# A change to a kernel

A Trainium2 kernel in raw Bass. Each change is traced through the code before it is run; then its result is given, and at the end why.

## The inputs

The reference program's inputs, by name, type and shape:

~~~text
L0_attn_x: float32 [32, 512, 256]
L0_attn_ln1_w: float32 [256]
L0_attn_ln1_b: float32 [256]
L0_attn_ln2_w: float32 [256]
L0_attn_ln2_b: float32 [256]
L0_attn_q_w: float32 [256, 256]
L0_attn_q_b: float32 [256]
L0_attn_k_w: float32 [256, 256]
L0_attn_k_b: float32 [256]
L0_attn_v_w: float32 [256, 256]
L0_attn_v_b: float32 [256]
L0_attn_o_w: float32 [256, 256]
L0_attn_o_b: float32 [256]
L0_attn_in_proj_w: float32 [256, 1024]
L0_attn_conv_w: float32 [512, 4]
L0_attn_conv_b: float32 [512]
L0_attn_x_proj_w: float32 [512, 48]
L0_attn_dt_w: float32 [16, 512]
L0_attn_dt_b: float32 [512]
L0_attn_A_log: float32 [512, 16]
L0_attn_D_param: float32 [512]
L0_attn_ssm_out_w: float32 [512, 256]
L0_attn_mix_weight: float32 [256]
L0_attn_ffn_w1: float32 [256, 1024]
L0_attn_ffn_b1: float32 [1024]
L0_attn_ffn_w2: float32 [1024, 256]
L0_attn_ffn_b2: float32 [256]
L0_ffn_base_w: float32 [256, 256]
L0_ffn_base_b: float32 [256]
L0_ffn_lora_A: float32 [8, 256, 16]
L0_ffn_lora_B: float32 [8, 16, 256]
L0_ffn_router_w: float32 [8, 256]
L0_ffn_router_b: float32 [8]
L0_c: float32 [32, 256]
L0_wmod: float32 [256, 1536]
~~~

## The kernel

This version passes the check below. Parts that the changes do not touch are left out, as marked.

~~~python
from contextlib import ExitStack
import concourse.bass as bass
from concourse import mybir
ALU = mybir.AluOpType
ACT = mybir.ActivationFunctionType
F32 = mybir.dt.float32
BF16 = mybir.dt.bfloat16
AX_X = mybir.AxisListType.X
B, L, D = 32, 512, 256
P = 128
TB = L // P
KT = D // P
H, HD = 16, 16
G = 4
NG = H // G
DI = 2 * D
J = DI // P
N = 16
R = 16
K_CONV = 4
FF = 4 * D
FT = FF // P
E, LR = 8, 16
EPS = 1e-5
LORA_SCALE = 2.0
JP = 2
UNITS = N * J // JP
SCANS = UNITS * JP
PASSES = J // JP
PASS = SCANS // PASSES
BANKS = 4
DECAYS = 2
DECAY_BANK = [e % DECAYS for e in range(SCANS)]
if DECAYS == 3:
    DECAY_BANK[-1] = 1
RING = 8
BC_SLOTS = 4
POOL_C = [e for e in range(SCANS) if e // JP % 4 == 3 or e % (4 * JP) == 2 * JP - 1]
DVE_C = [e for e in range(SCANS) if e not in POOL_C]
Q_PART = [0, 0, 1, 1, 2, 0]
K_PART = [0, 1, 0, 1, 0, 2]
TERMS = len(Q_PART)
QK_LOADS = 7
QK_SET = [0, 1, 2, 1]
QK_ROWS = TERMS * HD
MASKED = -1e30
HEADS = [1, 1, 2, 4]
STS = sum(G // n for n in HEADS)
class Signal:
    def __init__(self, sem, per):
        self.sem, self.per = sem, per
class Batch:
    def __init__(self, reg, off):
        self.reg, self.off = reg, off
    @property
    def index(self):
        return self.off if self.reg is None else self.reg * 2 + self.off
    def next(self, n=1):
        return Batch(self.reg, self.off + n)
    def at(self, signal, n=None):
        n = signal.per if n is None else n
        fixed = self.off * signal.per + n
        return fixed if self.reg is None else self.reg * (2 * signal.per) + fixed
    def wait(self, engine, signal, n=None):
        engine.wait_ge(signal.sem, self.at(signal, n))
    def wait_last(self, engine, signal, n=None):
        n = signal.per if n is None else n
        if self.reg is None and self.off == 0:
            return
        engine.wait_ge(signal.sem, self.next(-1).at(signal, n))
class Bank:
    def __init__(self):
        self.last = None
    def fill(self, pe, b, freed_by, n, needs=None):
        if self.last is not None:
            before, signal, count = self.last
            if needs is None or signal is not needs[0] or before.off > b.off:
                before.wait(pe, signal, count)
                if needs is not None and signal is needs[0]:
                    needs = None
            elif before.off == b.off:
                needs = signal, max(count, needs[1])
        if needs is not None:
            b.wait(pe, *needs)
        self.last = b, freed_by, n
    def into_loop(self, reg):
        b, signal, n = self.last
        self.last = Batch(reg, b.off), signal, n
        self.entry = b.off, signal, n
    def out_of_loop(self, turns):
        b, signal, n = self.last
        assert self.entry == (b.off - 2, signal, n)
        self.last = Batch(None, b.off + turns - 2), signal, n
def adaln_block(nc: bass.Bass, d, out):
    ctx = ExitStack()
    with ctx:
        def sb(name, shape, dt=F32):
            return ctx.enter_context(nc.sbuf_tensor(name, shape, dt))
        def pb(name):
            return ctx.enter_context(nc.psum_tensor(name, [P, 512], F32))
        def sem(name):
            return ctx.enter_context(nc.semaphore(name))
        def sig(name, per):
            return Signal(sem(name), per)
        def dram(name, shape, dt=F32):
            return nc.dram_tensor(name, shape, dt).ap()
# ... lines 107 to 127 left out
        A = sb("A", [P, J, N])
# ... lines 129 to 154 left out
        qkf = dbc
        vt = sb("vt", [P, TB, H, HD + 1])
        qk_parts = [qkp, ht[:].rearrange("p t f -> p (t f)").bitcast(BF16)[:, 0:3 * L].rearrange("p (c t) -> p c t", c=3)]
        def stats_tiles(name):
            return (sb(name + "_st", [P, TB, 6]), sb(name + "_mv", [P, TB, 2]), sb(name + "_rs", [P, TB]),
                    sb(name + "_nm", [P, TB]))
        lns = [stats_tiles(f"ln{n}") for n in range(4)]
        REGION = 12544
        region = sb("region", [P, REGION])
        at = [0]
        def view(words, dt=F32):
            v = region[:, at[0]:at[0] + words]
            at[0] += words
            assert at[0] <= REGION
            return v if dt == F32 else v.bitcast(dt)
        Qs, Ks = [], []
        for s in range(3):
            Qs.append(view(G * L // 2, BF16).rearrange("p (h t) -> p h t", h=G))
            Ks.append(view(G * L // 2, BF16).rearrange("p (h t) -> p h t", h=G))
        probs = [view(G * n).rearrange("p (h t) -> p h t", h=G) for n in (L, L - P)]
        shared = at[0]
        oT = view(L)
        otok = view(TB * D).rearrange("p (t f) -> p t f", t=TB)
        aoT = view(KT * L).rearrange("p (k t) -> p k t", k=KT)
        at[0] = shared
        h2T = view(KT * L).rearrange("p (k t) -> p k t", k=KT)
        xr = view(TB * D).rearrange("p (t f) -> p t f", t=TB)
        mod_g = view(3 * D).rearrange("p (a f) -> p a f", a=3)
        def gT(b):
            return scan_in[:, b.off % 2].rearrange("p a j t -> p (a j) t")
        def ygT(b):
            return dts[:, b.off % 2]
        def nrm(b):
            return us[:, b.off % 2, 0:2].rearrange("p a (t f) -> p (a t) f", f=D)
        def ax(b):
            return us[:, b.off % 2, 2].rearrange("p (t f) -> p t f", t=TB)
        def axT(b):
            return us[:, b.off % 2, 3]
        at[0] = 0
        c_raw = view(D)
# ... lines 195 to 219 left out
        pM = [pb(f"pM{m}") for m in range(BANKS)]
# ... lines 221 to 236 left out
        xt_ps, xt_ok = sig("xt_ps", KT), sig("xt_ok", KT)
        qk_ps, qk_hi, qk_f, qk_r = sig("qk_ps", 4), sig("qk_hi", 4), sig("qk_f", 4), sig("qk_r", 4)
        qk_mid, qk_lo, qk_out = sig("qk_mid", 4), sig("qk_lo", 4), [sig(f"qk_out{n}", 32) for n in range(2)]
        v_ps, v_ok = sig("v_ps", 2), sig("v_ok", 2)
        xs_ps, xs_a, xs_c, xc_ok = sig("xs_ps", J), sig("xs_a", J), sig("xs_c", 3 * J), sig("xc_ok", 1)
        xp_ps, xp_ok, bc_out = sig("xp_ps", 1), sig("xp_ok", 1), sig("bc_out", 16 * PASSES)
# ... lines 243 to 248 left out
        def product_after(e):
            return (pp_ok, POOL_C.index(e) + 1) if e in POOL_C else (p_ok, DVE_C.index(e) + 1)
        def decay_read_after(e):
            return (s_ok, e + 1) if e in POOL_C else product_after(e)
# ... lines 253 to 265 left out
        n3, h3_ps, h3_ok = sig("n3", TB), sig("h3_ps", KT), sig("h3_ok", KT)
        rt_ps, rt_c, ex_ok = sig("rt_ps", 1), sig("rt_c", 5), sig("ex_ok", 1)
        rk_ok, kp_ok, wk_ok, es_ok, ew_ok = (sig("rk_ok", 1), sig("kp_ok", 1), sig("wk_ok", 1), sig("es_ok", 2),
                                             sig("ew_ok", 1))
        la_ps, ax_ok, axt_ps, axt_ok = sig("la_ps", 1), sig("ax_ok", 1), sig("axt_ps", 1), sig("axt_ok", 1)
        xb_ok = sig("xb_ok", 1)
        x2_half, o_half = sem("x2_half"), sem("o_half")
        out_ps, o_sum, o_gb, o_fin, out_done = (sig("out_ps", 2), sig("o_sum", 2), sig("o_gb", 1),
                                                sig("o_fin", 1), sig("out_done", 16))
        def scores_after(g, kb, h):
            return g * STS + sum(G // n for n in HEADS[:kb]) + h // HEADS[kb] + 1
        block = ctx.enter_context(nc.Block())
        def drive(eng, order, step, banks=()):
            def turn(b, first, last):
                for name, shift in order:
                    if not (first and shift < 0 or last and shift > 0):
                        step(name, b.next(shift))
            for name, shift in order:
                if shift > 0:
                    step(name, Batch(None, 0))
            for n in range(B):
                turn(Batch(None, n), n == 0, n == B - 1)
            for name, shift in order:
                if shift < 0:
                    step(name, Batch(None, B - 1))
        def router_parts():
            parts = pM[bank_of("route")][:, 0:4 * TB * E].rearrange("p (c t e) -> p c t e", t=TB, e=E)
            return parts[:, 0], parts[:, 1], parts[:, 2], parts[:, 3]
        def parity(b):
            return b.off % 2
        def is_last(b):
            return b.index == B - 1
        def half_of(tile, n):
            return tile[:, 2 * n:2 * n + 2]
        def half_row(ap):
            return ap.unsqueeze(1).broadcast_to([P, 2, D])
        @block.sync
        def _(sp):
            n_loads = {}
            def load(dst, src, landed):
                n_loads[landed.name] = n_loads.get(landed.name, 0) + 1
                sp.dma_start(dst, src).then_inc(landed, 16)
# ... lines 308 to 337 left out
                    load(ln2[:, n], d["ln2_" + w].rearrange("(j p) -> p j", p=P), w_late)
                load(f1_b[:], d["ffn_b1"].rearrange("(j p) -> p j", p=P), w_late)
                for k in range(KT):
                    load(w_la[:, k, :].rearrange("p (e r) -> p e r", e=E),
                         d["lora_A"][:, k * P:(k + 1) * P, :].rearrange("e p r -> p e r"), w_late)
            assert n_loads == {"w_first": FIRST_LOADS, "w_loaded": N_LOADS - ACT_LOADS, "w_late": LATE_LOADS}, n_loads
            sp.wait_ge(ones_stored, 16)
            sp.wait_ge(dve_c, DVE_SETUP)
            for s in range(3):
                sp.dma_start(Ks[s][QK_ROWS:QK_ROWS + 2], ones_d).then_inc(ones_in, 16)
            sp.dma_start(mod_cols.rearrange("b p c -> p b c"), mod_t).then_inc(cols_stored, 16)
            def bc_row(b, k, row):
                slot = k % BC_SLOTS
                before, last = (b, k - BC_SLOTS) if k >= BC_SLOTS else (b.next(-1), k - BC_SLOTS + UNITS)
                if before.reg is not None or before.off >= 0:
                    if row == 0:
                        before.wait(sp, b_ok, last + 1)
                    else:
                        if (JP * last in POOL_C) != (JP * last + JP - 1 in POOL_C):
                            before.wait(sp, *product_after(JP * last))
                        before.wait(sp, *product_after(JP * last + JP - 1))
                sp.dma_start(bc[:, slot, row], bc_d[b.index, k // N, row * N + k % N].partition_broadcast(P))\
                  .then_inc(bc_in[row][slot], 16)
            def step(name, b):
                if name[:2] in ("rb", "rc"):
                    bc_row(b, int(name[2:]), int(name[1] == "c"))
                elif name == "load" and b.reg is None and b.off == 0:
                    pass
                elif name == "load":
# ... lines 367 to 373 left out
                elif name[:2] == "qk":
                    n = int(name[2])
                    b.wait(sp, qk_lo, n + 1)
                    sp.dma_start(qk_d[b.index, n // 2, :, (n % 2) * P:(n % 2 + 1) * P].rearrange("c p t -> p c t"),
                                 qk_parts[n % 2][:]).then_inc(qk_out[n % 2].sem, 16)
                elif name == "xp":
                    b.wait(sp, xp_ok)
                    sp.dma_start(bc_d[b.index, 0], dbc[R:R + 2 * N, :]).then_inc(bc_out.sem, 16)
                    b.wait_last(sp, t_ps, STS)
                    sp.dma_start(bc_d[b.index, 1], dbc[R:R + 2 * N, :]).then_inc(bc_out.sem, 16)
                elif name[:2] == "ld":
                    g = int(name[2])
# ... lines 386 to 392 left out
                    else:
                        b.wait_last(sp, t_ps, (4 if g == 1 else 3) * STS)
                    q_src, k_src = (qk_d[b.index, op, :, g * G * HD:(g + 1) * G * HD]
                                    .rearrange("c (r h) t -> r c (h t)", h=G) for op in range(2))
# ... lines 397 to 403 left out
                    if g == 0:
                        b.wait(sp, bc_out)
                    sp.dma_start(Ks[s][2 * pair:3 * pair], k_src[:, 0:3:2]).then_inc(qks_in[s].sem, 16)
                elif name[:2] == "mt":
# ... lines 408 to 417 left out
                elif name == "xr":
                    sp.wait_ge(built, CLEARED)
                    b.wait_last(sp, o_fin)
                    b.wait(sp, so_ps)
                    sp.dma_start(xr, d["x"][b.index].rearrange("(t p) f -> p t f", p=P)).then_inc(xr_in.sem, 16)
                    for a, col in ((0, 2), (1, 5), (2, 6)):
                        sp.dma_start(mod_g[:, a], mod_rows[b.index, col * D:(col + 1) * D].partition_broadcast(P))\
                          .then_inc(modg_in.sem, 16)
                    if b.reg is None and b.off == 0:
                        sp.wait_ge(cols_stored, 16)
                    sp.dma_start(mod_f[:], mod_cols[b.index]).then_inc(modf_in.sem, 16)
                elif name == "put":
                    b.wait(sp, o_fin)
                    sp.dma_start(out[b.index].rearrange("(t p) f -> p t f", p=P), nrm(b)).then_inc(out_done.sem, 16)
            drive(sp, ORDER["SP"], step)
            sp.wait_ge(out_done.sem, 16 * B)
            sp.wait_ge(hres_out.sem, 16 * B)
            for n in range(2):
                sp.wait_ge(qk_out[n].sem, 32 * B)
            sp.wait_ge(bc_out.sem, 16 * PASSES * B)
        @block.gpsimd
        def _(pool):
            count = [0]
            def link(ins):
                count[0] += 1
                ins.then_inc(pool_c, 1)
                pool.wait_ge(pool_c, count[0])
            for tile, value in ((c_raw, 0.0), (rt_raw, 0.0), (w_xp[:], 0.0), (w_dt[:], 0.0)):
                nc.gpsimd.memset(tile, value).then_inc(built, 1)
            nc.gpsimd.memset(eps4[:], EPS).then_inc(built, 1)
            nc.gpsimd.memset(mhalf4[:], -0.5).then_inc(built, 1)
            nc.gpsimd.memset(mone4[:], -1.0).then_inc(built, 1)
            nc.gpsimd.memset(vt[:], 1.0).then_inc(built, 1)
            nc.gpsimd.memset(ones_b, 1.0).then_inc(built, 1)
            link(nc.gpsimd.memset(ident[:], 0.0))
            nc.gpsimd.affine_select(out=ident[:], in_=ident[:], compare_op=ALU.not_equal, fill=1.0,
# ... lines 454 to 457 left out
            def rstd(b, n):
                _, mvt, rst, nmt = lns[n]
                b.wait(pool, mv[n])
                nc.gpsimd.tensor_tensor(rst[:], mvt[:, :, 1], eps4[:], ALU.add).then_inc(ve[n].sem, 1)
                nc.gpsimd.tensor_tensor(nmt[:], mvt[:, :, 0], mone4[:], ALU.mult).then_inc(nm[n].sem, 1)
                b.wait(pool, ve[n])
                nc.gpsimd.tensor_tensor(rst[:], rst[:], mhalf4[:], ALU.pow).then_inc(rs[n].sem, 1)
                b.wait(pool, rs[n])
                b.wait(pool, nm[n], 1)
                nc.gpsimd.tensor_tensor(nmt[:], nmt[:], rst[:], ALU.mult).then_inc(nm[n].sem, 1)
            def row(ap):
                return ap.unsqueeze(1).broadcast_to([P, TB, D])
            def row_in(b, k, row):
                return Signal(bc_in[row][k % BC_SLOTS], 16 * UNITS // BC_SLOTS), 16 * (k // BC_SLOTS + 1)
            def times_c(b, e):
                slot = state[:, e % RING]
                b.wait(pool, s_ok, e + 1)
                b.wait(pool, *row_in(b, e // JP, 1))
                nc.gpsimd.tensor_tensor(slot, slot, bc[:, e // JP % BC_SLOTS, 1, :], ALU.mult).then_inc(pp_ok.sem, 1)
            def fill_states(b, k):
                e, at_ = k * JP, k * JP % RING
                if e >= RING:
                    b.wait(pool, y_ok, e + JP - RING)
                else:
                    b.wait_last(pool, y_ok, SCANS + e + JP - RING)
                if k % N == 0:
                    b.wait(pool, u_ok, k // N + 1)
                b.wait(pool, *row_in(b, k, 0))
                nc.gpsimd.tensor_tensor(state[:, at_:at_ + JP], us[:, parity(b), k // N * JP:(k // N + 1) * JP, :],
                                        bc[:, k % BC_SLOTS, 0, :].unsqueeze(1).broadcast_to([P, JP, L]),
                                        ALU.mult).then_inc(b_ok.sem, 1)
            def step(name, b):
# ... lines 490 to 493 left out
                elif name == "l0s":
                    rstd(b, 0)
                elif name == "l0a":
                    b.wait(pool, n0)
                    b.wait(pool, moda_in)
                    b.wait_last(pool, qk_out[1])
                    nc.gpsimd.tensor_tensor(ht[:], xt[:], row(mod_a[:, 1, :]), ALU.mult).then_inc(h_made.sem, 1)
                elif name == "l0b":
                    b.wait(pool, h_made, 1)
                    nc.gpsimd.tensor_tensor(ht[:], ht[:], row(mod_a[:, 0, :]), ALU.add).then_inc(h_made.sem, 1)
                elif name == "l0c":
                    b.wait(pool, h_made, 2)
                    if b.off == 0:
                        pool.wait_ge(dve_c, OB_READY)
                    nc.gpsimd.tensor_tensor(xt[:], ht[:], row(ob_row[:]), ALU.add).then_inc(h_made.sem, 1)
                elif name == "l1s":
                    rstd(b, 1)
                elif name[:2] == "qr":
                    n = int(name[2])
                    b.wait(pool, qk_f, n + 1)
                    nc.gpsimd.tensor_tensor(qkf[:], qkf[:], qk_parts[n % 2][:, 0], ALU.subtract).then_inc(qk_r.sem, 1)
                elif name[:2] == "ql":
                    n = int(name[2])
                    b.wait(pool, qk_mid, n + 1)
                    nc.gpsimd.tensor_tensor(qk_parts[n % 2][:, 2], qkf[:], qk_parts[n % 2][:, 1], ALU.subtract)\
                      .then_inc(qk_lo.sem, 1)
                elif name in ("u0", "u1"):
                    par = parity(b)
                    half = slice(int(name[1]) * J // 2, (int(name[1]) + 1) * J // 2)
                    b.wait(pool, dt_ok, int(name[1]) + 1)
                    nc.gpsimd.tensor_tensor(us[:, par, half], dts[:, par, half], xc[:, half], ALU.mult)\
                      .then_inc(u_ok.sem, 1)
                elif name == "l2s":
                    rstd(b, 2)
                elif name == "f1_0":
                    b.wait(pool, n2)
                    nc.gpsimd.tensor_tensor(x1[:], x1[:], row(f2b_row[:]), ALU.add).then_inc(x1b.sem, 1)
                elif name == "x2" and is_last(b):
                    pass
                elif name == "x2":
                    b.wait(pool, r_ok)
                    b.wait(pool, modg_in)
                    b.wait(pool, xr_in)
                    nc.gpsimd.tensor_tensor(nrm(b), x1[:], row(mod_g[:, 0, :]), ALU.mult).then_inc(x2_ok.sem, 1)
                elif name == "x2b" and is_last(b):
                    pass
                elif name == "x2b":
                    b.wait(pool, x2_ok, 1)
                    nc.gpsimd.tensor_tensor(xr, xr, nrm(b), ALU.add).then_inc(x2_ok.sem, 1)
                elif name == "l3s":
                    rstd(b, 3)
                elif name == "xb":
                    b.wait(pool, n3)
                    nc.gpsimd.tensor_tensor(xr, xr, row(mod_g[:, 2, :]), ALU.add).then_inc(xb_ok.sem, 1)
                elif name == "gb" and is_last(b):
                    pass
                elif name == "gb":
                    b.wait(pool, o_sum)
                    nc.gpsimd.tensor_tensor(nrm(b), nrm(b), row(mod_g[:, 1, :]), ALU.mult).then_inc(o_gb.sem, 1)
                elif name == "put" and is_last(b):
                    pass
                elif name == "put":
                    b.wait(pool, o_gb)
                    b.wait(pool, xb_ok)
                    nc.gpsimd.tensor_tensor(nrm(b), nrm(b), xr, ALU.add).then_inc(o_fin.sem, 1)
            pool.wait_ge(built, BUILT)
            drive(pool, ORDER["POOL"], step)
        @block.scalar
        def _(act):
            n_loads = [0]
            def load(dst, src):
                n_loads[0] += 1
                act.dma_start(dst, src).then_inc(w_loaded, 16)
            act.wait_ge(c_in, 16)
            act.activation(c_raw, c_raw, ACT.Silu).then_inc(act_c, 1)
            act.wait_ge(built, CLEARED)
            def normalise(b, n, dst, src, sig_):
                rst, nmt = lns[n][2:]
                b.wait(act, nm[n])
                for t in range(TB):
                    act.activation(dst[:, t, :], src[:, t, :], ACT.Identity, scale=rst[:, t:t + 1],
                                   bias=nmt[:, t:t + 1]).then_inc(sig_.sem, 1)
            act.dma_start(alpha, d["mix_weight"].partition_broadcast(P)).then_inc(alpha_in, 16)
# ... lines 577 to 594 left out
            assert n_loads[0] == ACT_LOADS, n_loads[0]
            Batch(None, 0).wait(act, h_made)
            normalise(Batch(None, 0), 1, ht, ht, n1)
            act.wait_ge(w_loaded, 16 * N_LOADS)
            act.activation(A[:], A[:], ACT.Exp).then_inc(act_c, 1)
            act.wait_ge(act_c, 3)
            act.activation(A[:], A[:], ACT.Copy, scale=-1.0).then_inc(act_c, 1)
            act.wait_ge(built, BUILT)
            act.wait_ge(act_c, 4)
            def decay(b, e):
                k = e // JP
                j, n = k // N * JP + e % JP, k % N
                if e % PASS == 0:
                    b.wait(act, dt_ok, e // PASS + 1)
                scanned = (DECAY_BANK + DECAY_BANK[:e])[::-1].index(DECAY_BANK[e])
                if scanned < e:
                    b.wait(act, *decay_read_after(e - 1 - scanned))
                else:
                    b.wait_last(act, *decay_read_after(SCANS + e - 1 - scanned))
                act.activation(pD[DECAY_BANK[e]][:], dts[:, parity(b), j], ACT.Exp,
                               scale=A[:, j, n:n + 1]).then_inc(a_ok.sem, 1)
            def step(name, b):
# ... lines 617 to 629 left out
                elif name == "ud":
                    b.wait(act, u_ok)
                    for j in range(J):
                        act.activation(xc[:, j], xc[:, j], ACT.Copy, scale=D_par[:, j:j + 1]).then_inc(xd_ok.sem, 1)
                elif name[:2] == "xt":
                    k = int(name[2])
                    b.wait(act, xt_ps, k + 1)
                    if k == 0:
                        b.wait_last(act, z_ps)
                        b.wait_last(act, xs_ps)
                        b.wait_last(act, v_ps)
                    act.activation(xnT[:, k], pM[bank_of(name)][:], ACT.Identity, scale=ln1[:, 0, k:k + 1],
                                   bias=ln1[:, 1, k:k + 1]).then_inc(xt_ok.sem, 1)
                elif name[:2] == "qk":
                    n = int(name[2])
                    b.wait(act, qk_ps, n + 1)
                    if n >= 2:
                        b.wait(act, qk_out[n % 2], 16)
                    else:
                        b.wait_last(act, qk_out[n % 2])
                    act.activation(qk_parts[n % 2][:, 0], pM[bank_of(name)][:], ACT.Identity,
                                   bias=qkv_b[:, n // 2, n % 2:n % 2 + 1]).then_inc(qk_hi.sem, 1)
                    if n:
                        b.wait(act, qk_lo, n)
                    else:
                        b.wait_last(act, dt_ps)
                        b.wait_last(act, bc_out)
                    act.activation(qkf[:], pM[bank_of(name)][:], ACT.Identity,
                                   bias=qkv_b[:, n // 2, n % 2:n % 2 + 1]).then_inc(qk_f.sem, 1)
                elif name[:2] == "qm":
                    n = int(name[2])
                    b.wait(act, qk_r, n + 1)
                    act.activation(qk_parts[n % 2][:, 1], qkf[:], ACT.Copy).then_inc(qk_mid.sem, 1)
                elif name[0] == "v":
                    n = int(name[1])
                    b.wait(act, v_ps, n + 1)
                    b.wait_last(act, pv_ok)
                    act.activation(vt[:, 2 * n:2 * n + 2, :, 0:HD],
                                   pM[bank_of(name)][:].rearrange("p (t h r) -> p t h r", t=2, h=H),
                                   ACT.Copy).then_inc(v_ok.sem, 1)
                elif name[:3] in ("xs0", "xs1", "xs2", "xs3"):
                    j = int(name[2])
                    b.wait(act, xs_ps, j + 1)
                    b.wait_last(act, d_done, j // JP + 1)
                    act.activation(xc[:, j], pM[bank_of(name)][:], ACT.Identity, scale=conv_w[:, j, K_CONV - 1:K_CONV],
                                   bias=conv_b[:, j:j + 1]).then_inc(xs_a.sem, 1)
                elif name == "xsilu":
                    b.wait(act, xs_c)
                    act.activation(xc[:], xc[:], ACT.Silu).then_inc(xc_ok.sem, 1)
                elif name == "xp":
                    b.wait(act, xp_ps)
                    b.wait(act, qk_lo)
                    act.activation(dbc[:], pM[bank_of(name)][:], ACT.Copy).then_inc(xp_ok.sem, 1)
                elif name[:2] == "dt":
                    j = int(name[2])
                    b.wait(act, dt_ps, j + 1)
                    if not (b.reg is None and b.off < 2):
                        b.next(-2).wait(act, out_done)
                    act.activation(dts[:, parity(b), j], pM[bank_of(name)][:], ACT.Identity, bias=dt_b[:, j:j + 1])\
                       .then_inc(dt_x.sem, 1)
                elif name == "sp2":
                    for jp in range(PASSES):
                        dt = dts[:, parity(b), jp * JP:(jp + 1) * JP]
                        b.wait(act, dt_x, (jp + 1) * JP)
                        act.activation(dt, dt, ACT.Softplus).then_inc(dt_ok.sem, 1)
                elif name in ("z0", "z1", "z2", "z3"):
                    n = int(name[1])
                    b.wait(act, z_ps, n + 1)
                    b.wait_last(act, yt_ps)
                    act.activation(zs[:, n], pM[bank_of(name)][:], ACT.Copy).then_inc(z_raw.sem, 1)
                elif name == "zsilu":
                    b.wait(act, z_raw)
# ... lines 702 to 714 left out
                elif name[:2] == "mt":
# ... lines 716 to 719 left out
                    else:
                        b.wait_last(act, mrow_in)
                    act.activation(mrow[:, 0], pM[bank_of(name)][0:16, 0:P], ACT.Copy, scale=-1.0).then_inc(mr_ok.sem, 1)
                elif name[:2] == "oe":
                    g = int(name[2])
# ... lines 725 to 728 left out
                    b.wait(act, pv_ok, (g + 1) * TB)
                    act.activation(oT, pM[bank_of(f"pv{g}_0")][:], ACT.Copy).then_inc(o_ev.sem, 1)
                elif name[:2] == "ot":
                    k = int(name[2])
# ... lines 733 to 735 left out
                elif name[:2] == "yt":
                    j = int(name[2])
                    b.wait(act, yt_ps, j + 1)
                    b.wait_last(act, so_ps)
                    act.activation(ygT(b)[:, j], pM[bank_of(name)][:], ACT.Copy).then_inc(yt_ok.sem, 1)
                elif name[:3] == "h2t":
                    k = int(name[3])
# ... lines 743 to 757 left out
                elif name[:3] == "h3t":
                    k = int(name[3])
                    b.wait(act, h3_ps, k + 1)
                    b.wait(act, modf_in)
                    act.activation(h2T[:, k], pM[bank_of(name)][:], ACT.Identity, scale=mod_f[:, KT + k:KT + k + 1],
                                   bias=mod_f[:, k:k + 1]).then_inc(h3_ok.sem, 1)
                elif name == "route2":
                    b.wait(act, rk_ok)
                    b.wait(act, kp_ok)
                    act.activation(ew[:], router_parts()[2], ACT.Exp).then_inc(ex_ok.sem, 1)
                elif name in ("out0", "out1") and is_last(b):
                    pass
                elif name in ("out0", "out1"):
                    n = int(name[3])
                    b.wait(act, out_ps, n + 1)
                    act.activation(nrm(b)[:, 2 * n:2 * n + 2], pM[bank_of(name)][:].rearrange("p (t f) -> p t f", t=2),
                                   ACT.Copy).then_inc(o_sum.sem, 1)
                elif name == "axt":
                    b.wait(act, axt_ps)
                    act.activation(axT(b), pM[bank_of(name)][:], ACT.Copy).then_inc(axt_ok.sem, 1)
            drive(act, ORDER["ACT"], step)
        @block.tensor
        def _(pe):
            pe.wait_ge(built, BUILT)
            pe.wait_ge(act_c, 1)
            n_pe = [0]
            def done(ins, read_by):
                n_pe[0] += 1
                ins.then_inc(pe_c, 1)
                pe.wait_ge(dve_c, read_by)
            for k in range(KT):
                t = pe.transpose(pM[0][:, k * P:(k + 1) * P], c_raw[:, k * P:(k + 1) * P], ident[:])
            done(t, 1)
# ... lines 791 to 812 left out
            def next_bank(name, b, freed_by, n, needs=None):
                banks[bank_of(name)].fill(pe, b, freed_by, n, needs)
                return pM[bank_of(name)]
            def y_part(t, jj):
                at_ = t % 2 * JP * P + jj * P
                return pY[t // 2][:, at_:at_ + P]
            def skip_part(b, jp):
                b.wait(pe, xd_ok)
                if jp:
                    b.wait(pe, gated, jp * TB // 2)
                else:
                    b.wait_last(pe, gated)
                for t in range(TB):
                    for jj in range(JP):
                        ins = pe.matmul(y_part(t, jj), xc[:, jp * JP + jj, t * P:(t + 1) * P], ident[:],
                                        is_transpose=True, start=(t % 2 == 0 and jj == 0), stop=False,
                                        skip_group_check=True)
                ins.then_inc(d_done.sem, 1)
            def add(b, e):
                b.wait(pe, *product_after(e))
                for t in range(TB):
                    ins = pe.matmul(y_part(t, e % JP), state[:, e % RING, t * P:(t + 1) * P],
                                    ident[:], is_transpose=True, start=False,
                                    stop=(e % PASS >= PASS - JP), skip_group_check=True)
                ins.then_inc(y_ok.sem, 1)
            def turned(name, src, sig_, b, freed_by, n, needs=None):
                ps = next_bank(name, b, freed_by, n, needs)
                for t in range(TB):
                    ins = pe.transpose(ps[:, t * P:(t + 1) * P], src(t), ident[:])
                ins.then_inc(sig_.sem, 1)
# ... lines 843 to 855 left out
            def step(name, b):
# ... lines 857 to 862 left out
                elif name[:2] == "xt":
                    k = int(name[2])
                    b.wait(pe, n1)
                    turned(name, lambda t: ht[:, t, k * P:(k + 1) * P], xt_ps, b, xt_ok, k + 1)
                elif name[:2] == "qk":
                    n = int(name[2])
                    ps = next_bank(name, b, qk_f, n + 1, (xt_ok, KT))
                    for k in range(KT):
                        ins = pe.matmul(ps[:], w_qkv[:, n // 2, k, (n % 2) * P:(n % 2 + 1) * P], xnT[:, k],
                                        start=(k == 0), stop=(k == KT - 1))
                    ins.then_inc(qk_ps.sem, 1)
                elif name[0] == "v":
                    n = int(name[1])
                    ps = next_bank(name, b, v_ok, n + 1)
                    for t in range(2):
                        for k in range(KT):
                            ins = pe.matmul(ps[:, t * D:(t + 1) * D], xnT[:, k, (2 * n + t) * P:(2 * n + t + 1) * P],
                                            w_qkv[:, 2, k, :], start=(k == 0), stop=(k == KT - 1))
                    ins.then_inc(v_ps.sem, 1)
                elif name in ("xs0", "xs1", "xs2", "xs3"):
                    j = int(name[2])
                    ps = next_bank(name, b, xs_c, 3 * j + 3)
                    for k in range(KT):
                        ins = pe.matmul(ps[:], w_in[:, k, j * P:(j + 1) * P], xnT[:, k],
                                        start=(k == 0), stop=(k == KT - 1))
                    ins.then_inc(xs_ps.sem, 1)
                elif name == "xp":
                    b.wait(pe, xc_ok)
                    ps = next_bank(name, b, xp_ok, 1)
                    for j in range(J):
                        ins = pe.matmul(ps[:], w_xp[:, j, :], xc[:, j], start=(j == 0), stop=(j == J - 1))
                    ins.then_inc(xp_ps.sem, 1)
                elif name[:2] == "dt":
                    j = int(name[2])
# ... lines 897 to 900 left out
                elif name in ("z0", "z1", "z2", "z3"):
                    n = int(name[1])
                    ps = next_bank(name, b, z_raw, n + 1, (xt_ok, KT))
                    for k in range(KT):
                        ins = pe.matmul(ps[:], xnT[:, k, n * P:(n + 1) * P], w_in[:, k, DI:2 * DI],
# ... lines 906 to 1008 left out
                elif name == "axt":
                    turned(name, lambda t: ax(b)[:, t, :], axt_ps, b, axt_ok, 1, (ax_ok, 1))
                elif name in ("out0", "out1"):
                    n = int(name[3])
                    ps = next_bank(name, b, o_sum, n + 1, (axt_ok, 1))
                    for t in range(2):
                        tok = slice((2 * n + t) * P, (2 * n + t + 1) * P)
                        for k in range(KT):
                            pe.matmul(ps[:, t * D:(t + 1) * D], h2T[:, k, tok], w_base[:, k, :],
                                      start=(k == 0), stop=False)
                        ins = pe.matmul(ps[:, t * D:(t + 1) * D], axT(b)[:, tok], w_lb[:], start=False, stop=True)
                    ins.then_inc(out_ps.sem, 1)
            drive(pe, ORDER["PE"], step, banks)
        @block.vector
        def _(dve):
            count = [0]
            def link(ins):
                count[0] += 1
                ins.then_inc(dve_c, 1)
                dve.wait_ge(dve_c, count[0])
            v = nc.vector
            dve.wait_ge(built, BUILT)
            dve.wait_ge(pe_c, 1)
            link(v.tensor_copy(cT, pM[0][:].rearrange("p (k b) -> p k b", b=P)[:, 0:KT, 0:B]))
            def stats(b, n, src):
                st, mvt = lns[n][:2]
                for t in range(TB):
                    v.bn_stats(st[:, t, :], src[:, t, :]).then_inc(bn[n].sem, 1)
                b.wait(dve, bn[n])
                v.memset(held[:], 0.0)
                for t in range(TB):
                    v.bn_aggr(mvt[:, t, :], st[:, t, :]).then_inc(mv[n].sem, 1)
# ... lines 1041 to 1089 left out
            def scan(b, e):
                b.wait(dve, a_ok, e + 1)
                b.wait(dve, b_ok, e // JP + 1)
                decay, h = pD[DECAY_BANK[e]][:], state[:, e % RING]
                v.tensor_tensor_scan(h if e in POOL_C else decay, decay, h, 0.0, ALU.mult, ALU.add)\
                 .then_inc(s_ok.sem, 1)
            def times_c(b, e):
                slot = e // JP % BC_SLOTS
                b.wait(dve, s_ok, e + 1)
                b.wait(dve, Signal(bc_in[1][slot], 16 * UNITS // BC_SLOTS), 16 * (e // JP // BC_SLOTS + 1))
                v.tensor_tensor(state[:, e % RING], pD[DECAY_BANK[e]][:], bc[:, slot, 1, :], ALU.mult)\
                 .then_inc(p_ok.sem, 1)
            def step(name, b):
                if name[:4] == "scan":
                    scan(b, int(name[4:]))
# ... lines 1105 to 1132 left out
                elif name[:2] == "mt":
# ... lines 1134 to 1136 left out
                    v.scalar_tensor_tensor(out=mrow[:, 1], in0=pS[0:16, 0:P], scalar=-1.0, in1=mrow[:, 0],
                                           op0=ALU.mult, op1=ALU.subtract).then_inc(mr_ok.sem, 1)
                elif name[:2] == "on":
                    g = int(name[2])
# ... lines 1141 to 1214 left out
                                    pM[bank_of(name)][:].rearrange("p (t e r) -> p t e r", t=TB, e=E),
                                    ew[:].unsqueeze(3).broadcast_to([P, TB, E, LR]), ALU.mult)\
                     .then_inc(ax_ok.sem, 1)
                    if is_last(b):
                        b.wait(dve, xb_ok)
                        for n in range(2):
                            b.wait(dve, out_ps, n + 1)
                            v.tensor_tensor(half_of(nrm(b), n), pM[bank_of(f"out{n}")][:].rearrange("p (t f) -> p t f", t=2),
                                            half_row(mod_g[:, 1, :]), ALU.mult).then_inc(o_half, 1)
                            dve.wait_ge(o_half, n + 1)
                            ins = v.tensor_tensor(half_of(nrm(b), n), half_of(nrm(b), n), half_of(xr, n), ALU.add)
                        ins.then_inc(o_fin.sem, 1)
            drive(dve, ORDER["DVE"], step)
MAX_FILLS = ([(3, [h]) for h in range(G)] + [(2, [h]) for h in range(G)]
             + [(1, [0, 1]), (1, [2, 3]), (0, [0, 1, 2, 3])])
N_LOADS = 24
ACT_LOADS = 17
FIRST_LOADS = 8
LATE_LOADS = 7
CLEARED = 4
BUILT = 11
MODS_READY = 10
MODS_DONE = MODS_READY + 1
OB_READY = MODS_DONE + 1
BASE_DONE = OB_READY + 1
DVE_SETUP = BASE_DONE + 1 + BANKS + 6
MIX_READY = DVE_SETUP + 4
def parse(text):
    return [(name.lstrip("+-"), {"-": -1, "+": 1}.get(name[0], 0)) for name in text.split()]
ORDER = {engine: parse(text) for engine, text in {
    "SP": """
        -rc22 -ld3 -rb26 -rb24 -rc23 -mt2 -rc24 -rb28 -rb27 qk3 -rc25 -rc26 qk2 -rb29 -rc27 -rc28 -rb30 -rb31 xp
        -mt3 ld0 -rc29 rb0 rb1 rc0 -rc30 rb2 -rc31 rc1 rb3 -x1p rb5 rc2 rc3 rb4 rb6 rc4 rc5 rb7 +load rc6 rc8 rb8
        rb9 rc9 rc7 rb12 rb11 rc10 rb10 ld1 rc11 -xr rc12 mt0 rb13 rb14 rb16 rb15 rc13 rc14 rb17 rc16 ld2 rc15 +qk0
# ... lines 1249 to 1284 left out
    """,
    "DVE": """
        +l0s c13 scan14 scan15 scan16 scan17 mx0_9 c16 c17 scan18 c18 scan19 mx0_10 mx1_0 scan20 mx1_1 mt0 c20
        scan21 +l1s scan22 c21 scan23 scan24 c24 -f2_0 scan25 c25 -f2_1 scan26 mx1_2 mx1_3 scan27 mx1_4 mx1_5 c26
        mx1_6 -l3s mx1_7 +xs0 scan28 +xs1 mx1_8 c28 scan29 mx1_9 c29 scan30 mx1_10 scan31 scan32 mt1 -route c32
        -esum scan33 -lora c33 mx2_0 scan34 scan35 c34 mx2_1 gate0 mx2_2 scan36 mx2_3 c36 scan37 mx2_4 scan38 c37
        mx2_5 mx2_6 scan39 mx2_7 mx2_8 scan40 scan41 c40 mx2_9 c41 mx2_10 scan42 c42 scan43 scan44 +xs2 +xs3 mt2 on0
        scan45 mx3_0 mx3_1 mx3_2 mx3_3 c44 mx3_4 c45 scan46 scan47 mx3_5 scan48 mx3_6 c48 scan49 mx3_7 scan50 c49
        c50 mx3_8 scan51 mx3_9 mx3_10 scan52 mt3 c52 scan53 c53 scan54 scan55 on1 scan56 c56 scan57 on2 c57 +mx0_0
        +mx0_1 scan58 c58 +mx0_2 +mx0_3 scan59 scan60 c60 scan61 c61 scan62 scan63 on3 +scan0 +c0 gate1 +scan1
        +scan2 +c1 +c2 +scan3 +mx0_4 +scan4 +scan5 +c4 +mx0_5 +c5 +scan6 +scan7 +scan8 +scan9 +c8 sso0 sso1 l2s
        +mx0_6 +c9 +scan10 +scan11 +c10 +mx0_7 +scan12 +mx0_8 +scan13 +c12
    """,
}.items()}
PLACE = {}
PLACE.update((name, 0) for name in """
    f2_1 mx1_3 mx1_6 st0_0_1 mx1_8 h3t0 st0_1_1 mt1 st0_1_3 axt out0 mx2_3 st0_3_0 mx2_8 st1_0_3 st1_1_1 st1_1_3
    st1_3_0 mt2 mx3_0 mx3_4 st2_0_2 mx3_7 st2_1_2 st2_1_3 st2_2_2 st3_0_0 on1 st3_1_0 v0 ot1 yt2 mx0_5 z1 h2t0
    f1_1 f1_4 mt0
""".split())
PLACE.update((name, 1) for name in """
    mx1_1 mx1_2 mx1_4 xs0 st0_0_3 st0_1_0 h3t1 route qk3 out1 st0_2_0 st0_2_2 mx2_6 st1_0_0 st1_0_1 st1_1_0
    mx2_10 st1_2_2 xs3 mx3_1 xp dt0 st2_1_0 mx3_8 mx3_9 pv2_0 on2 mx0_1 mx0_2 pv3_0 on3 ot0 yt0 yt3 sso0 mx0_6
    mx0_8 f1_2 mx0_9 f1_7
""".split())
PLACE.update((name, 2) for name in """
    f2_0 xt1 qk0 qk1 st0_0_2 mx1_9 mx1_10 st0_1_2 mx2_0 mx2_2 pv0_0 st1_1_2 pv1_0 mx3_3 mx3_5 mx3_6 st2_0_3 dt2
    mx3_10 st2_2_0 st2_3_0 st3_0_1 st3_0_2 mx0_0 mx0_3 st3_1_3 st3_2_2 v1 yt1 mx0_4 sso1 mx0_7 h2t1 f1_0 f1_3
    f1_6 mx0_10 mx1_0
""".split())
PLACE.update((name, 3) for name in """
    xt0 st0_0_0 mx1_5 mx1_7 xs1 qk2 lora mx2_1 mx2_4 mx2_5 mx2_7 st1_0_2 mx2_9 st1_2_0 xs2 on0 mx3_2 st2_0_0
    st2_0_1 dt1 st2_1_1 dt3 mt3 st3_0_3 st3_1_1 st3_1_2 st3_2_0 st3_3_0 z0 z2 f1_5 z3
""".split())
def bank_of(name):
    return PLACE[name]
_INS = ["x", "ln1_w", "ln1_b", "ln2_w", "ln2_b", "q_w", "q_b", "k_w", "k_b", "v_w", "v_b", "o_w", "o_b",
        "in_proj_w", "conv_w", "conv_b", "x_proj_w", "dt_w", "dt_b", "A_log", "D_param", "ssm_out_w",
        "mix_weight", "ffn_w1", "ffn_b1", "ffn_w2", "ffn_b2"]
_INS = {**{n: "L0_attn_" + n for n in _INS},
        **{n: "L0_ffn_" + n for n in ("base_w", "base_b", "lora_A", "lora_B", "router_w", "router_b")},
        "c": "L0_c", "wmod": "L0_wmod"}
def kernel(**inputs):
# ... lines 1328 to 1333 left out
    for name, full in _INS.items():
        a = _np.ascontiguousarray(inputs[full])
        arrays[f"in_{name}_dram"] = a
        args[name] = nc.dram_tensor(f"in_{name}_dram", a.shape, _mybir.dt.from_np(a.dtype), kind="ExternalInput").ap()
    out = nc.dram_tensor("out_dram", (B, L, D), _mybir.dt.float32, kind="ExternalOutput").ap()
# ... lines 1339 to 1342 left out
~~~

## The check

Each version is built for the chip and then run in the instruction-level simulator with its race detector on. The run must end, and the outputs must be finite and agree with the reference within bounds. A version can fail by a data race, a semaphore race, a deadlock, NaN or inf, wrong values, a read of memory that it has not written, or a refusal by the build. The simulator fills memory that was never written with NaN and refuses most reads of bytes that still belong to an earlier tile.

## Change 1, to the kernel above

~~~diff
--- before.py
+++ after.py
@@ -173,6 +173,7 @@
             Ks.append(view(G * L // 2, BF16).rearrange("p (h t) -> p h t", h=G))
         probs = [view(G * n).rearrange("p (h t) -> p h t", h=G) for n in (L, L - P)]
         shared = at[0]
+        qk_first = region[:, shared:shared + 4 * L].rearrange("p (n t) -> p n t", n=4)
         oT = view(L)
         otok = view(TB * D).rearrange("p (t f) -> p t f", t=TB)
         aoT = view(KT * L).rearrange("p (k t) -> p k t", k=KT)
@@ -275,19 +276,24 @@
         def scores_after(g, kb, h):
             return g * STS + sum(G // n for n in HEADS[:kb]) + h // HEADS[kb] + 1
         block = ctx.enter_context(nc.Block())
-        def drive(eng, order, step, banks=()):
+        def drive(eng, order, step, early, banks=()):
             def turn(b, first, last):
                 for name, shift in order:
                     if not (first and shift < 0 or last and shift > 0):
                         step(name, b.next(shift))
-            for name, shift in order:
-                if shift > 0:
-                    step(name, Batch(None, 0))
-            for n in range(B):
-                turn(Batch(None, n), n == 0, n == B - 1)
+            opening = [(name, 0) for name, shift in order if shift > 0]
+            opening += [(name, shift) for name, shift in order if shift >= 0]
+            for name in early:
+                opening.remove((name, 0))
+            for name, n in [(name, 0) for name in early] + opening:
+                step(name, Batch(None, n))
+            for n in range(1, B):
+                turn(Batch(None, n), False, n == B - 1)
             for name, shift in order:
                 if shift < 0:
                     step(name, Batch(None, B - 1))
+        def residual_of(b, n):
+            return qk_first[:, n] if b.off == 0 else qkf[:]
         def router_parts():
             parts = pM[bank_of("route")][:, 0:4 * TB * E].rearrange("p (c t e) -> p c t e", t=TB, e=E)
             return parts[:, 0], parts[:, 1], parts[:, 2], parts[:, 3]
@@ -347,6 +353,8 @@
                 sp.dma_start(Ks[s][QK_ROWS:QK_ROWS + 2], ones_d).then_inc(ones_in, 16)
             sp.dma_start(mod_cols.rearrange("b p c -> p b c"), mod_t).then_inc(cols_stored, 16)
             def bc_row(b, k, row):
+                if b.off == 0 and k == 0 and row == 0:
+                    b.wait(sp, bc_out)
                 slot = k % BC_SLOTS
                 before, last = (b, k - BC_SLOTS) if k >= BC_SLOTS else (b.next(-1), k - BC_SLOTS + UNITS)
                 if before.reg is not None or before.off >= 0:
@@ -429,7 +437,7 @@
                 elif name == "put":
                     b.wait(sp, o_fin)
                     sp.dma_start(out[b.index].rearrange("(t p) f -> p t f", p=P), nrm(b)).then_inc(out_done.sem, 16)
-            drive(sp, ORDER["SP"], step)
+            drive(sp, ORDER["SP"], step, EARLY["SP"])
             sp.wait_ge(out_done.sem, 16 * B)
             sp.wait_ge(hres_out.sem, 16 * B)
             for n in range(2):
@@ -511,11 +519,11 @@
                 elif name[:2] == "qr":
                     n = int(name[2])
                     b.wait(pool, qk_f, n + 1)
-                    nc.gpsimd.tensor_tensor(qkf[:], qkf[:], qk_parts[n % 2][:, 0], ALU.subtract).then_inc(qk_r.sem, 1)
+                    nc.gpsimd.tensor_tensor(residual_of(b, n), residual_of(b, n), qk_parts[n % 2][:, 0], ALU.subtract).then_inc(qk_r.sem, 1)
                 elif name[:2] == "ql":
                     n = int(name[2])
                     b.wait(pool, qk_mid, n + 1)
-                    nc.gpsimd.tensor_tensor(qk_parts[n % 2][:, 2], qkf[:], qk_parts[n % 2][:, 1], ALU.subtract)\
+                    nc.gpsimd.tensor_tensor(qk_parts[n % 2][:, 2], residual_of(b, n), qk_parts[n % 2][:, 1], ALU.subtract)\
                       .then_inc(qk_lo.sem, 1)
                 elif name in ("u0", "u1"):
                     par = parity(b)
@@ -557,7 +565,7 @@
                     b.wait(pool, xb_ok)
                     nc.gpsimd.tensor_tensor(nrm(b), nrm(b), xr, ALU.add).then_inc(o_fin.sem, 1)
             pool.wait_ge(built, BUILT)
-            drive(pool, ORDER["POOL"], step)
+            drive(pool, ORDER["POOL"], step, EARLY["POOL"])
         @block.scalar
         def _(act):
             n_loads = [0]
@@ -649,17 +657,17 @@
                         b.wait_last(act, qk_out[n % 2])
                     act.activation(qk_parts[n % 2][:, 0], pM[bank_of(name)][:], ACT.Identity,
                                    bias=qkv_b[:, n // 2, n % 2:n % 2 + 1]).then_inc(qk_hi.sem, 1)
-                    if n:
+                    if n and b.off:
                         b.wait(act, qk_lo, n)
-                    else:
+                    elif b.off:
                         b.wait_last(act, dt_ps)
                         b.wait_last(act, bc_out)
-                    act.activation(qkf[:], pM[bank_of(name)][:], ACT.Identity,
+                    act.activation(residual_of(b, n), pM[bank_of(name)][:], ACT.Identity,
                                    bias=qkv_b[:, n // 2, n % 2:n % 2 + 1]).then_inc(qk_f.sem, 1)
                 elif name[:2] == "qm":
                     n = int(name[2])
                     b.wait(act, qk_r, n + 1)
-                    act.activation(qk_parts[n % 2][:, 1], qkf[:], ACT.Copy).then_inc(qk_mid.sem, 1)
+                    act.activation(qk_parts[n % 2][:, 1], residual_of(b, n), ACT.Copy).then_inc(qk_mid.sem, 1)
                 elif name[0] == "v":
                     n = int(name[1])
                     b.wait(act, v_ps, n + 1)
@@ -678,7 +686,8 @@
                     act.activation(xc[:], xc[:], ACT.Silu).then_inc(xc_ok.sem, 1)
                 elif name == "xp":
                     b.wait(act, xp_ps)
-                    b.wait(act, qk_lo)
+                    if b.off:
+                        b.wait(act, qk_lo)
                     act.activation(dbc[:], pM[bank_of(name)][:], ACT.Copy).then_inc(xp_ok.sem, 1)
                 elif name[:2] == "dt":
                     j = int(name[2])
@@ -775,7 +784,7 @@
                 elif name == "axt":
                     b.wait(act, axt_ps)
                     act.activation(axT(b), pM[bank_of(name)][:], ACT.Copy).then_inc(axt_ok.sem, 1)
-            drive(act, ORDER["ACT"], step)
+            drive(act, ORDER["ACT"], step, EARLY["ACT"])
         @block.tensor
         def _(pe):
             pe.wait_ge(built, BUILT)
@@ -881,6 +890,8 @@
                     ins.then_inc(v_ps.sem, 1)
                 elif name in ("xs0", "xs1", "xs2", "xs3"):
                     j = int(name[2])
+                    if j == 0 and b.off == 0:
+                        b.wait(pe, xt_ok)
                     ps = next_bank(name, b, xs_c, 3 * j + 3)
                     for k in range(KT):
                         ins = pe.matmul(ps[:], w_in[:, k, j * P:(j + 1) * P], xnT[:, k],
@@ -1018,7 +1029,7 @@
                                       start=(k == 0), stop=False)
                         ins = pe.matmul(ps[:, t * D:(t + 1) * D], axT(b)[:, tok], w_lb[:], start=False, stop=True)
                     ins.then_inc(out_ps.sem, 1)
-            drive(pe, ORDER["PE"], step, banks)
+            drive(pe, ORDER["PE"], step, EARLY["PE"], banks)
         @block.vector
         def _(dve):
             count = [0]
@@ -1224,7 +1235,7 @@
                             dve.wait_ge(o_half, n + 1)
                             ins = v.tensor_tensor(half_of(nrm(b), n), half_of(nrm(b), n), half_of(xr, n), ALU.add)
                         ins.then_inc(o_fin.sem, 1)
-            drive(dve, ORDER["DVE"], step)
+            drive(dve, ORDER["DVE"], step, EARLY["DVE"])
 MAX_FILLS = ([(3, [h]) for h in range(G)] + [(2, [h]) for h in range(G)]
              + [(1, [0, 1]), (1, [2, 3]), (0, [0, 1, 2, 3])])
 N_LOADS = 24
@@ -1296,6 +1307,13 @@
         +mx0_6 +c9 +scan10 +scan11 +c10 +mx0_7 +scan12 +mx0_8 +scan13 +c12
     """,
 }.items()}
+EARLY = {engine: text.split() for engine, text in {
+    "SP": "load qk0 qk1 xp qk2 rb0 rc0 qk3 rb1 rc1 ld0 l1a",
+    "POOL": "l0s l0a l0b l0c l1s qr0 ql0 qr1 ql1 qr2 ql2 qr3 ql3 u0 fill0 fill1 u1",
+    "ACT": "l0a l1a xt0 xt1 xs0 xs1 xs2 xs3 qk0 xsilu qm0 qk1 qm1 qk2 xp qm2 dt0 dt1 qk3 dt2 dt3 qm3 sp2",
+    "PE": "xt0 xt1 xs0 xs1 xs2 xs3 qk0 qk1 qk2 qk3 xp dt0 dt1 dt2 dt3",
+    "DVE": "l0s l1s xs0 xs1 xs2 xs3",
+}.items()}
 PLACE = {}
 PLACE.update((name, 0) for name in """
     f2_1 mx1_3 mx1_6 st0_0_1 mx1_8 h3t0 st0_1_1 mt1 st0_1_3 axt out0 mx2_3 st0_3_0 mx2_8 st1_0_3 st1_1_1 st1_1_3
~~~

### Trace

1. Hunks in order.
- `qk_first`: a view of `region` at `shared`, four rows of L fp32, no slots added.
- `drive`: takes `early`. The first turn becomes a list `opening` with the early names pulled to the front. Later turns start at n = 1. `residual_of` picks `qk_first[:, n]` for `b.off == 0`, else `qkf`.
- SP `bc_row`: in batch 0, before row rb0, waits `bc_out`.
- Pool `qr`, `ql`: the residual operand goes through `residual_of`.
- ACT `qk`, `qm`: same operand; the waits on `qk_lo`, `dt_ps`, `bc_out` now apply only for `b.off` nonzero.
- ACT `xp`: the wait on `qk_lo` only for `b.off` nonzero.
- PE `xs0`: in batch 0 waits `xt_ok`.
- All five `drive` calls pass `EARLY[...]`; the new `EARLY` table fixes each engine's opening order. `PLACE` (PSUM bank per name) is untouched.

2. Extent of `qk_first`. Qs and Ks take 6 × 1024 = 6144 words, probs 2048 + 1536, so `shared` = 9728. The new view covers 9728 to 11776, inside 12544. It is fp32, so ACT writes and GpSimd reads and writes it legally in SBUF. `oT` (9728–10240), `otok` (10240–11264), part of `aoT`, `h2T` and `xr` share those bytes. Are any of them written in batch 0 before the last `ql`? `oT` is written by `oe` after `b.wait(act, pv_ok, (g + 1) * TB)`. That follows scores, which need the loaded Q and K, and these come out of `qk_d`, stored only after `qk_lo`. `xr` waits `so_ps` and is a `-` entry, later still. The setup views after `at[0] = 0` are in left-out lines, so their extent is not shown. No fault visible here.

3. Does `drive` keep the same multiset of steps? The old code ran `+` names for batch 0, then turn 0: shift 0 with batch 0, shift +1 with batch 1. `opening` holds (name, 0) for `+` names, then (name, shift) for shift >= 0, which is the same. `opening.remove((name, 0))` takes out one entry and raises if absent. Most names cannot be checked against the orders because much of `ORDER` is left out. The visible SP entries `qk2`, `qk3`, `xp`, `ld0`, `rb0`, `rc0`, `+load`, `+qk0` and the DVE entries `+l0s +l1s +xs0..+xs3` are all present with shift >= 0. The tail is unchanged: n = 31 is last.

4. The residual dependencies. For batch 0, n = 0..3 each use their own row, so ACT `qk1` writing row 1 cannot disturb Pool's row 0. `qk_parts[n % 2][:, 0]` for n >= 2 still waits `qk_out[n % 2]` at 16. `dbc` is no longer the batch 0 residual, so ACT `xp` may write it before `qk_lo` is complete. In batch 1, `qk0` still waits `wait_last` on `dt_ps` and `bc_out`. That alias is covered.

5. `xs0` before `qk0` on PE. The read of `xnT` used to lie behind the `(xt_ok, KT)` need of qk0; the added `b.wait(pe, xt_ok)` with count 2 supplies it for batch 0. Closed by that line.

6. Bank sequence on PE in the opening, using `PLACE`. PE order: xt0 xt1 xs0 xs1 xs2 xs3 qk0 qk1 qk2 qk3 xp dt0 dt1 dt2 dt3. Banks: xt0 3, xt1 2, xs0 1, xs1 3, xs2 3, xs3 1, qk0 2, qk1 2, qk2 3, qk3 1, xp 1, dt0 1, dt1 3, dt2 2, dt3 3.
- xs1 waits `xt_ok` 1 (xt0); xs2 waits `xs_c` 6; xs3 waits `xs_c` 3 from xs0.
- qk0 on bank 2: last was xt1 on `xt_ok`, the same signal as the need, so it waits `xt_ok` 2.
- qk1 on bank 2: waits `qk_f` 1, then `xt_ok` 2.
- qk2 on bank 3: last was xs2, waits `xs_c` 9.
- qk3 on bank 1: last was xs3, waits `xs_c` 12.
- xp on bank 1: `next_bank(name, b, xp_ok, 1)` has `needs` None. The last record is (batch 0, `qk_f`, 4), set by qk3's `next_bank(name, b, qk_f, n + 1, ...)`. So `before.wait(pe, signal, count)` makes PE wait for `qk_f` >= 4.

7. Who raises `qk_f` to 4, and can that happen before xp is done? The only increment printed is the second activation of ACT's `qk` step, one each for n = 0..3. ACT's opening is `... xs3 qk0 xsilu qm0 qk1 qm1 qk2 xp qm2 dt0 dt1 qk3 dt2 dt3 qm3 sp2`. After qk2 the value is 3. The next ACT step is `xp`, whose first line is `b.wait(act, xp_ps)`, that is `xp_ps` >= 1. `xp_ps` is raised by `ins.then_inc(xp_ps.sem, 1)` at the end of PE's `xp`, which sits behind the `qk_f` >= 4 wait of step 6. ACT `qk3`, which would give the fourth `qk_f`, comes after ACT `xp` in the same stream.

8. Is there a way out of that ring? ACT's stream is in program order; the Trainium skill states that the ScalarE queue is strict FIFO, and each engine has one instruction stream with its own program counter. The wait in ACT `xp` therefore holds everything behind it, `qk3` included. PE's wait holds its matmuls for xp, and its own qk3 matmul has already been issued, so nothing on PE can help. Could another fill replace the record on bank 1 between qk3 and xp? No, the two are adjacent in `EARLY["PE"]`, and the early list runs without interleaving. Could the count be met by a different increment? `qk_f` per batch is 4, and batch 1's activations come after batch 0's on ACT.

9. Does everything before that point get through, so the ring is really reached? ACT `xs0..xs3` need `xs_ps`, which PE gives. DVE's `xs` steps are in its opening, so `xs_c` reaches 12, then `xsilu` and `xc_ok` follow, and PE passes `xc_ok`. Within ACT, `qk2` waits `qk_out[0]` at 16, sent by SP `qk0` after `qk_lo` 1 from Pool `ql0`; `qm0` precedes it on ACT, so this is met. PE and ACT both arrive. The removed guard in ACT `xp` (`if b.off: b.wait(act, qk_lo)`) permits the reordering on the SBUF side. The PSUM bank shared by qk3 and xp still orders it the other way.

10. SP's new `bc_out` wait before rb0 needs both passes of batch 0's `xp` store, which itself waits `xp_ok`. SP is stuck too once ACT is stuck, a consequence and not a second cause.

11. Weighing. Races over `qk_first` were not found in printed lines, and a setup overlap lies in left-out lines. The cycle PE xp (`qk_f` 4) → ACT qk3 → behind ACT xp (`xp_ps` 1) → PE xp does not depend on timing and occurs in batch 0. The forecast is that the run stops in the opening with TensorE and ScalarE waiting on each other.

Verdict before the run: it deadlocks (chance of passing: 3 in 100).

### Result

The version deadlocked.

~~~text
DeadlockException: Deadlock detected!
simulate(): machine quiescent with 37 timeline(s) still parked — deadlock:
  core 0 I-14846: parked on SemWait { wait: SyncWait { sync_type: semaphore, id: 158, ant_name: Some("xp_ps"), wait_mode: sem_ge_imm, wait_value: Some(1), wait_reg: None }, receive_overhead_ns: 8 }
  core 0 I-28465: parked on SemWait { wait: SyncWait { sync_type: semaphore, id: 146, ant_name: Some("qk_f"), wait_mode: sem_ge_imm, wait_value: Some(4), wait_reg: None }, receive_overhead_ns: 29 }
  core 0 I-63357: parked on SemWait { wait: SyncWait { sync_type: semaphore, id: 187, ant_name: Some("s_ps"), wait_mode: sem_ge_imm, wait_value: Some(1), wait_reg: None }, receive_overhead_ns: 7 }
[cut]
~~~

## Trying a fix

Steps 6 to 8 found this ring. I-14846, parked on `xp_ps` >= 1, is ScalarE's `xp`; I-28465, parked on `qk_f` >= 4, is TensorE's bank 1 fill for `xp`. The new `EARLY["PE"]` row is at fault: `qk3` must follow `dt1`, as in `EARLY["ACT"]`. The cut list names no other root.

~~~diff
--- before.py
+++ after.py
@@ -1312,5 +1312,5 @@
     "POOL": "l0s l0a l0b l0c l1s qr0 ql0 qr1 ql1 qr2 ql2 qr3 ql3 u0 fill0 fill1 u1",
     "ACT": "l0a l1a xt0 xt1 xs0 xs1 xs2 xs3 qk0 xsilu qm0 qk1 qm1 qk2 xp qm2 dt0 dt1 qk3 dt2 dt3 qm3 sp2",
-    "PE": "xt0 xt1 xs0 xs1 xs2 xs3 qk0 qk1 qk2 qk3 xp dt0 dt1 dt2 dt3",
+    "PE": "xt0 xt1 xs0 xs1 xs2 xs3 qk0 qk1 qk2 xp dt0 dt1 qk3 dt2 dt3",
     "DVE": "l0s l1s xs0 xs1 xs2 xs3",
 }.items()}
~~~

On bank 1 `xp` now waits `xs_c` 12, `dt0` waits `xp_ok` 1 and `qk3` waits the drain of `dt0`, likely `dt_x` 1; ScalarE reaches each of these before its own `qk3`. `dt1` needs `qk_f` 3 and `dt2` needs `qk_f` 2, both already given. The steps and the counts per batch stay the same. What remains is a hidden fault: an overlap of `qk_first` with a setup view, or a crossing in the left-out orders. Chance of passing: 82 in 100.

The patched version passed the check.

The passing run confirms that the ring is gone and showed no second fault; it was not run on a chip. The patch cures the fault and gives up only that TensorE issues `qk3` before `xp`, `dt0` and `dt1`; ScalarE's order, the early rows and `qk_first` stay. The try says `qk3` "must follow `dt1`". By the printed banks a place between `dt0` and `dt1` would also break the ring. The drain of `dt0` rests on left-out lines, as the forecast says.

## Why change 1 failed

The rule comes from the code: `fill` makes TensorE wait for the reader of a bank's previous fill, and each engine follows its own list, so that reader must not stand behind a step that waits for the new fill. Before the change ScalarE's `xp` waited for all four `qk_lo`, so its `qk3` had to come first. A chip would hang too (not run): the Trainium skill's page on PSUM states that ScalarE's queue is strict FIFO, so its `qk3` cannot pass its `xp`.

The trace in hindsight. Steps 6 and 7 decided it, and they hold. Step 9's claim that `xs_c` reaches 12 rested in part on left-out lines of the vector engine; the parked waits in the message bear it out, since both engines got that far. Step 2's setup overlap and step 5's account of where `xs0` stood before the change rest on left-out lines as well. The patched version keeps `qk_first` and the early `xs0` with its `xt_ok` wait, and its run showed no race or wrong value from either; it does not show where `xs0` stood before. The trace named no second fault, and none appeared.

To carry over. When per-engine order lists are rewritten around a shared PSUM bank, find for each fill the bank's preceding fill on TensorE, and check that the reader which frees it stands earlier on its own engine than any step that waits for the new fill, directly or through another engine.
